# A change to a kernel

A Trainium2 kernel in Tile for eight cores. Each change is traced through the code before it is run; then its result is given, and at the end why.

## The inputs

From the reference program:

~~~python
kernel_name = 'mk_seq_preln_d1_jaxref_r4_1ec1fd'
~~~

The reference program's inputs, by name, type and shape, before any split over the cores:

~~~text
L0_attn_u: bfloat16 [2, 4096, 256]
L0_attn_W_in: bfloat16 [4640, 256]
L0_attn_conv_w: bfloat16 [4352, 4]
L0_attn_conv_b: bfloat16 [4352]
L0_attn_z_bias: bfloat16 [256]
L0_attn_D: bfloat16 [32]
L0_attn_W_out: bfloat16 [256, 256]
L0_ffn_weight: bfloat16 [256, 256]
L0_ffn_bias: bfloat16 [256]
L0_ffn_delta_w: bfloat16 [256, 8]
L0_ffn_delta_act: bfloat16 [1]
~~~

## The kernel

This version passes the check below. Lines that stand in the diff are not repeated here, as marked.

~~~python
import concourse.bass as bass
from concourse import mybir
from concourse.masks import make_identity
from concourse.kernels.custom_comms.mesh import tile_mesh_allgather_device
F32 = mybir.dt.float32
BF = mybir.dt.bfloat16
I32 = mybir.dt.int32
ACT = mybir.ActivationFunctionType
ALU = mybir.AluOpType
AX = mybir.AxisListType
PSUM = bass.MemoryType.PSUM
GROUPS = [list(range(8))]
HB = 4
RND = 6291456.0
EXPMASK = 0x7F800000
def input_shard_spec():
    return {}
def kernel(tc, ins, outs):
    nc = tc.nc
    u = ins["L0_attn_u"][:, :, :].rearrange("b l d -> (b l) d")
    W = ins["L0_attn_W_in"]
    cw = ins["L0_attn_conv_w"]
    cb = ins["L0_attn_conv_b"]
    out = outs[0][:, :, :].rearrange("b l d -> (b l) d")
    pid = nc.partition_id()
    V, S, T, G = nc.vector, nc.scalar, nc.tensor, nc.gpsimd
# ... lines 27 to 57 stand in the diff
            t = cp.tile([128, cols], BF, name=name)
            V.memset(t[:], fill_in)
            G.affine_select(out=t[:], in_=t[:], pattern=pattern, base=base, channel_multiplier=cm, compare_op=op, fill=fill)
            return t
        cumC = select("cumC", 128, 1.0, [[1, 128]], 0, -1, ALU.is_ge, 0.0)
# ... lines 63 to 85 stand in the diff
        m32 = cp.tile([128, 32], BF, name="m32")
        with nc.allow_low_precision("0/1 mask"):
            V.tensor_reduce(m32[:], idn[:].rearrange("p (g m) -> p m g", g=4), axis=AX.X, op=ALU.add)
        flag = cp.tile([128, 8], F32, name="flag")
        V.memset(flag[:], 1.0)
        V.memset(flag[:, 0:1], 0.0)
        V.memset(flag[:, 4:5], 0.0)
        hm = cp.tile([128, 1], F32, name="hm")
        V.tensor_copy(hm[:], flag[:, bass.ds(pid, 1)])
        uT = cp.tile([128, 2, HB + 1024], BF, name="uT")
        Xbd = cp.tile([128, 8, 2, 256], BF, name="Xbd")
        Xdd = mid.tile([128, 8, 2, 256], BF, name="Xdd")
        XD = cp.tile([128, 8, 256], BF, name="XD")
# ... lines 99 to 105 stand in the diff
        twod = cp.tile([128, 1], F32, name="twod")
# ... lines 107 to 134 stand in the diff
        def amax4(xd3, B4, mul):
            V.tensor_reduce(B4, xd3, axis=AX.X, op=ALU.max, apply_absolute_value=True)
            if mul is not None:
                V.tensor_scalar(B4, B4, mul, 1e-30, op0=ALU.mult, op1=ALU.max)
            else:
# ... lines 140 to 307 stand in the diff
            S.activation(th[:, 1:17], dw[:].rearrange("p a b -> p (a b)"), ACT.Tanh, scale=4.0)
# ... lines 309 to 321 stand in the diff
            wi = s0.tile([128, 16], F32, name="wi")
            S.activation(wd[:], th[:, 1:17], ACT.Exp, scale=LN2H)
            S.activation(wi[:], th[:, 1:17], ACT.Exp, scale=-LN2H)
            B4 = s0.tile([128, 16], F32, name="wB4")
            Wf3 = Wf[:].rearrange("p a (b k) -> p (a b) k", k=32)
            amax4(Wf3, B4[:], None)
            xw = s0.tile([128, 512], F32, name="xw")
            V.tensor_tensor(xw[:].rearrange("p (b k) -> p b k", k=32), Wf3, wi[:].unsqueeze(2).broadcast_to([128, 16, 32]), op=ALU.mult)
            qw = s0.tile([128, 512], BF, name="qw")
            fp4(s0, 512, xw[:], B4[:], qw[:])
# ... lines 332 to 355 stand in the diff
            G.tensor_tensor(tmp[:], Sin[:, 32 * q8:32 * q8 + 32].rearrange("p (q e) -> p q e", e=8).unsqueeze(3).broadcast_to([128, 4, 8, 16]),
# ... lines 357 to 387 stand in the diff
                        for ql in range(8):
                            q = 8 * k + ql
                            for r in range(2):
                                for c in range(2):
                                    tk = 128 * i + 64 * c
                                    T.matmul(pg[64 * c:64 * c + 64, r, ql, :], BT[64 * r:64 * r + 64, q, tk:tk + 64], CT[64 * r:64 * r + 64, q, tk:tk + 64], start=True, stop=True, tile_position=(64 * r, 64 * c))
# ... lines 394 to 420 stand in the diff
                    G.tensor_tensor(rs[:, 0:1], rs[:, 0:1], mhalf[:], op=ALU.pow)
# ... lines 422 to 442 stand in the diff
~~~

## The check

Each version is built for the chip and then run in the instruction-level simulator with its race detector on. The run must end, and the outputs must be finite and agree with the reference within bounds. A version can fail by a data race, a semaphore race, a deadlock, NaN or inf, wrong values, a read of memory that it has not written, or a refusal by the build. The simulator fills memory that was never written with NaN and refuses most reads of bytes that still belong to an earlier tile. Tile gives a tile its slot at its first write; tiles of one tag take their slots in the order in which the code first writes them, while other ready work may be reordered; a deadlock over slots is found when the kernel is built.

## Change 1, to the kernel above

~~~diff
--- before.py
+++ after.py
@@ -27,31 +27,53 @@
     from contextlib import ExitStack
     with ExitStack() as es:
         cp = es.enter_context(tc.tile_pool(name="const", bufs=1))
-        Rp = es.enter_context(tc.tile_pool(name="Rp", bufs=3))
-        U = cp.tile([128, 8, 256], BF, name="U")
-        for hh in range(2):
-            nc.sync.dma_start(out=U[:, 4 * hh:4 * hh + 4, :], in_=u[bass.ds(pid * 1024 + 512 * hh, 512), :].rearrange("(i p) d -> p i d", p=128))
-        Uh = cp.tile([128, 256], BF, name="Uh")
-        V.memset(Uh[:], 0.0)
-        nc.sync.dma_start(out=Uh[0:3, :], in_=u[bass.ds(((pid + 7) % 8) * 1024 + 1021, 3), :])
         mid_cm = tc.tile_pool(name="mid", bufs=1)
         mid = mid_cm.__enter__()
+        s2_cm = tc.tile_pool(name="s2", bufs=2, reuse_waits="tile")
+        s2 = s2_cm.__enter__()
         s1_cm = tc.tile_pool(name="s1", bufs=2)
         s1 = s1_cm.__enter__()
+        drp = es.enter_context(tc.tile_pool(name="drp", bufs=1, space=bass.MemoryType.DRAM))
+        U = cp.tile([128, 8, 256], BF, name="U")
+        Uh = s1.tile([128, 256], BF, name="Uh", bufs=1)
+        V.memset(Uh[:], 0.0)
         WT = cp.tile([128, 2, 4640], BF, name="WT")
         def load_w(r0, r1):
             nc.sync.dma_start_transpose(WT[:, :, r0:r1], W[r0:r1, :])
+        load_w(256, 768)
+        for hh in range(2):
+            S.dma_start(out=U[:, 4 * hh:4 * hh + 4, :], in_=u[bass.ds(pid * 1024 + 512 * hh, 512), :].rearrange("(i p) d -> p i d", p=128))
+        S.dma_start(out=Uh[0:3, :], in_=u[bass.ds(((pid + 7) % 8) * 1024 + 1021, 3), :])
+        load_w(4608, 4640)
+        cbn = s1.tile([32, 2, 64], BF, name="cbn", bufs=1)
+        for a in range(2):
+            nc.sync.dma_start(out=cbn[:, a, :], in_=cb[256:4352].rearrange("(G a g x) -> a G g x", G=8, a=2, g=4)[a])
+        load_w(768, 1280)
         load_w(0, 256)
-        load_w(4352, 4640)
+        load_w(1280, 2304)
+        load_w(2304, 4608)
         cwb = s1.tile([128, 256, 4], BF, name="cwb", bufs=1)
-        nc.gpsimd.dma_start(out=cwb[:], in_=cw[0:256, :].unsqueeze(0).broadcast_to([128, 256, 4]))
         wp = s1.tile([128, 8, 2, 8], BF, name="wp", bufs=1)
-        nc.gpsimd.dma_start(out=wp[:], in_=cw[256:4352, :].rearrange("(G a p o) t -> p G a (o t)", G=8, a=2, p=128, o=2), allow_slow_non_contiguous=True)
-        load_w(256, 768)
-        load_w(768, 2304)
-        load_w(2304, 4352)
+        cbx = cp.tile([1, 256], BF, name="cbx")
+        Dbc = cp.tile([128, 32], BF, name="Dbc")
+        WoT = cp.tile([128, 2, 256], BF, name="WoT")
+        zb = cp.tile([1, 256], BF, name="zb")
+        fb = cp.tile([1, 256], BF, name="fb")
+        Wf = mid.tile([128, 2, 256], BF, name="Wf")
+        dw = mid.tile([128, 2, 8], BF, name="dw")
+        da = mid.tile([128, 1], BF, name="da")
+        nc.sync.dma_start_transpose(WoT[:], ins["L0_attn_W_out"][:, :])
+        nc.sync.dma_start(out=zb[:], in_=ins["L0_attn_z_bias"][:].unsqueeze(0))
+        nc.sync.dma_start(out=fb[:], in_=ins["L0_ffn_bias"][:].unsqueeze(0))
+        nc.sync.dma_start(out=Wf[:], in_=ins["L0_ffn_weight"][:, :].rearrange("(a p) d -> p a d", p=128))
+        nc.sync.dma_start(out=dw[:], in_=ins["L0_ffn_delta_w"][:, :].rearrange("(a p) d -> p a d", p=128))
+        nc.sync.dma_start(out=da[:], in_=ins["L0_ffn_delta_act"][:].unsqueeze(0).broadcast_to([128, 1]))
         idn = cp.tile([128, 128], BF, name="idn")
         make_identity(nc, idn[:])
+        nc.gpsimd.dma_start(out=wp[:], in_=cw[256:4352, :].rearrange("(G a p o) t -> p G a (o t)", G=8, a=2, p=128, o=2), allow_slow_non_contiguous=True)
+        nc.gpsimd.dma_start(out=cwb[:], in_=cw[0:256, :].unsqueeze(0).broadcast_to([128, 256, 4]))
+        nc.gpsimd.dma_start(out=cbx[:], in_=cb[0:256].unsqueeze(0))
+        nc.gpsimd.dma_start(out=Dbc[:], in_=ins["L0_attn_D"][:].unsqueeze(0).broadcast_to([128, 32]))
         ones = cp.tile([1, 128], BF, name="ones")
         V.memset(ones[:], 1.0)
         def select(name, cols, fill_in, pattern, base, cm, op, fill):
@@ -63,23 +85,14 @@
         V.memset(cumC[0:64, 64:128], 0.0)
         sufC = select("sufC", 128, 1.0, [[-1, 128]], 0, 1, ALU.is_gt, 0.0)
         V.memset(sufC[64:128, 0:64], 0.0)
-        cbx = cp.tile([1, 256], BF, name="cbx")
-        nc.gpsimd.dma_start(out=cbx[:], in_=cb[0:256].unsqueeze(0))
-        Dbc = cp.tile([128, 32], BF, name="Dbc")
-        nc.gpsimd.dma_start(out=Dbc[:], in_=ins["L0_attn_D"][:].unsqueeze(0).broadcast_to([128, 32]))
-        cbn = s1.tile([32, 2, 64], BF, name="cbn", bufs=1)
-        for a in range(2):
-            nc.sync.dma_start(out=cbn[:, a, :], in_=cb[256:4352].rearrange("(G a g x) -> a G g x", G=8, a=2, g=4)[a])
         cbr = s1.tile([32, 2, 2, 32], BF, name="cbr", bufs=1)
         V.tensor_copy(cbr[:], cbn[:].rearrange("p a (k o) -> p a o k", o=2))
-        nsuf = cp.tile([128, 128], BF, name="nsuf")
-        V.tensor_scalar(nsuf[:], sufC[:], -1.0, None, op0=ALU.mult)
-        tri = cp.tile([128, 64], BF, name="tri")
+        tri = s1.tile([128, 64], BF, name="tri", bufs=1)
         V.tensor_copy(tri[0:64, :], cumC[0:64, 0:64])
         V.tensor_copy(tri[64:128, :], cumC[64:128, 64:128])
-        neg = cp.tile([128, 64], BF, name="neg")
+        neg = s1.tile([128, 64], BF, name="neg", bufs=1)
         V.tensor_scalar(neg[:], tri[:], -1.0, 30000.0, op0=ALU.add, op1=ALU.mult)
-        half = cp.tile([128, 2, 128], BF, name="half")
+        half = s1.tile([128, 2, 128], BF, name="half", bufs=1)
         V.memset(half[:], 0.0)
         V.memset(half[0:64, 0, :], 1.0)
         V.memset(half[64:128, 1, :], 1.0)
@@ -99,7 +112,7 @@
         BT = cp.tile([128, 16, 1024], BF, name="BT")
         CT = cp.tile([128, 16, 1024], BF, name="CT")
         E1 = cp.tile([128, 8, 32], F32, name="E1")
-        ds_ = cp.tile([128, 8, 32], F32, name="ds_")
+        ds_ = mid.tile([128, 8, 32], F32, name="ds_")
         A = cp.tile([128, 16, 17], F32, name="A")
         WqT = cp.tile([128, 2, 256], BF, name="WqT")
         gate = cp.tile([128, 8, 256], BF, name="gate")
@@ -107,28 +120,30 @@
         itwod = cp.tile([128, 1], F32, name="itwod")
         eps = cp.tile([128, 1], F32, name="eps")
         S2 = cp.tile([128, 16, 16, 16], BF, name="S2")
-        dth = cp.tile([128, 256], BF, name="dth")
+        CSX = cp.tile([128, 8, 128], BF, name="CSX")
+        CK = cp.tile([128, 32, 64], BF, name="CK")
+        F = cp.tile([128, 32, 64], BF, name="F")
+        ind = cp.tile([128, 16, 64], BF, name="ind")
         V.memset(eps[:], 1e-5)
-        mhalf = cp.tile([128, 1], F32, name="mhalf")
+        mhalf = s1.tile([128, 1], F32, name="mhalf")
         V.memset(mhalf[:], -0.5)
         S.preload_act_table_set("natural_log_exp_and_others")
         V.memset(A[:], 0.0)
         Dg = mid.tile([128, 8, 16, 32], BF, name="Dg")
-        G.memset(Xbd[:].bitcast(I32), 0)
         def fp4(wk, bsz, xd, B4, q):
             nb = bsz // 32
             B = wk.tile([128, nb], F32, name="qB")
             B6 = wk.tile([128, 2, nb], BF, name="qB6")
-            V.tensor_scalar(B[:], B4, 0.25, None, op0=ALU.mult)
+            V.tensor_scalar(B[:], B4, 0.25 * RND, None, op0=ALU.mult)
             V.tensor_scalar(B6[:, 0, :], B4, 1.5, None, op0=ALU.mult)
             V.tensor_scalar(B6[:, 1, :], B4, -1.5, None, op0=ALU.mult)
             p = wk.tile([128, bsz], F32, name="qp")
             V.tensor_scalar(p[:].bitcast(I32), xd.bitcast(I32), EXPMASK, None, op0=ALU.bitwise_and)
             p3 = p[:].rearrange("p (b k) -> p b k", k=32)
-            V.tensor_tensor(p3, p3, B[:].unsqueeze(2).broadcast_to([128, nb, 32]), op=ALU.max)
+            V.scalar_tensor_tensor(p3, p3, RND, B[:].unsqueeze(2).broadcast_to([128, nb, 32]), op0=ALU.mult, op1=ALU.max)
             s = wk.tile([128, bsz], F32, name="qs")
-            V.scalar_tensor_tensor(s[:], p[:], RND, xd, op0=ALU.mult, op1=ALU.add)
-            V.scalar_tensor_tensor(q, p[:], -RND, s[:], op0=ALU.mult, op1=ALU.add)
+            G.tensor_tensor(s[:], p[:], xd, op=ALU.add)
+            G.tensor_tensor(q, s[:], p[:], op=ALU.subtract)
             q3 = q.rearrange("p (b k) -> p b k", k=32)
             V.tensor_tensor(q3, q3, B6[:, 0, :].unsqueeze(2).broadcast_to([128, nb, 32]), op=ALU.min)
             V.tensor_tensor(q3, q3, B6[:, 1, :].unsqueeze(2).broadcast_to([128, nb, 32]), op=ALU.max)
@@ -140,168 +155,211 @@
                 V.tensor_scalar(B4, B4, 1e-30, None, op0=ALU.max)
             V.tensor_scalar(B4.bitcast(I32), B4.bitcast(I32), EXPMASK, None, op0=ALU.bitwise_and)
         cbq = cp.tile([128, 8, 4], F32, name="cbq")
-        with tc.tile_pool(name="ps1", bufs=1, space=PSUM) as ps:
-            mv = s1.tile([128, 9, 2], F32, name="mv", bufs=1)
-            rs = s1.tile([128, 9], F32, name="rs", bufs=1)
-            un = s1.tile([128, 9, 256], BF, name="un", bufs=1)
-            def ln1(lo, hi):
-                for i in range(lo, hi):
-                    src = U[:, i, :] if i < 8 else Uh[:]
-                    st = s1.tile([128, 6], F32, name="st")
-                    V.bn_stats(st[:], src)
-                    V.bn_aggr(mv[:, i, :], st[:])
-                S.activation(rs[:, lo:hi], mv[:, lo:hi, 1], ACT.Ln, bias=eps[:])
-                S.activation(rs[:, lo:hi], rs[:, lo:hi], ACT.Exp, scale=-0.5)
-                if hi == 9:
-                    V.tensor_tensor(rs[:, 8:9], rs[:, 8:9], hm[:], op=ALU.mult)
-                for i in range(lo, hi):
-                    src = U[:, i, :] if i < 8 else Uh[:]
-                    V.tensor_scalar(un[:, i, :], src, mv[:, i, 0:1], rs[:, i:i + 1], op0=ALU.subtract, op1=ALU.mult)
-                for i in range(lo, hi):
-                    tp = ps.tile([128, 2, 128], BF, name="tp", bufs=2)
-                    for h in range(2):
-                        T.transpose(tp[:, h, :], un[:, i, 128 * h:128 * h + 128], idn[:])
-                    if i == 8:
-                        S.activation(uT[:, :, HB - 3:HB], tp[:, :, 0:3], ACT.Copy)
-                    else:
-                        S.activation(uT[:, :, HB + 128 * i:HB + 128 * i + 128], tp[:], ACT.Copy)
-            ln1(0, 4)
-            ln1(4, 9)
-            Wx = s1.tile([128, 2, 4, 256], BF, name="Wx", bufs=1)
+        sv = cp.tile([128, 8, 4, 4], BF, name="sv")
+        ps_cm = tc.tile_pool(name="psA", bufs=1, space=PSUM, reuse_waits="tile")
+        ps = ps_cm.__enter__()
+        def big(dt_=F32, shape=(128, 2, 512)):
+            return ps.tile(list(shape), dt_, name="big", bufs=3)
+        def ms(shape, dt_=F32):
+            return ps.tile(list(shape), dt_, name="ms", bufs=2)
+        mv = s1.tile([128, 9, 2], F32, name="mv", bufs=1)
+        rs = s1.tile([128, 9, 2], F32, name="rs", bufs=1)
+        un = s1.tile([128, 9, 256], BF, name="un", bufs=1)
+        def ln1(lo, hi):
+            for i in range(lo, hi):
+                src = U[:, i, :] if i < 8 else Uh[:]
+                st = s1.tile([128, 6], F32, name="st", bufs=4)
+                V.bn_stats(st[:], src)
+                V.bn_aggr(mv[:, i, :], st[:])
+            S.activation(rs[:, lo:hi, 0], mv[:, lo:hi, 1], ACT.Ln, bias=eps[:])
+            S.activation(rs[:, lo:hi, 0], rs[:, lo:hi, 0], ACT.Exp, scale=-0.5)
+            if hi == 9:
+                V.tensor_tensor(rs[:, 8, 0:1], rs[:, 8, 0:1], hm[:], op=ALU.mult)
+            V.scalar_tensor_tensor(rs[:, lo:hi, 1], mv[:, lo:hi, 0], -1.0, rs[:, lo:hi, 0], op0=ALU.mult, op1=ALU.mult)
+            for i in range(lo, hi):
+                src = U[:, i, :] if i < 8 else Uh[:]
+                if i % 2 == 0:
+                    S.activation(un[:, i, :], src, ACT.Identity, scale=rs[:, i, 0:1], bias=rs[:, i, 1:2])
+                else:
+                    V.tensor_scalar(un[:, i, :], src, rs[:, i, 0:1], rs[:, i, 1:2], op0=ALU.mult, op1=ALU.add)
+            for i in range(lo, hi):
+                tp = ms([128, 2, 128], BF)
+                for h in range(2):
+                    T.transpose(tp[:, h, :], un[:, i, 128 * h:128 * h + 128], idn[:])
+                if i == 8:
+                    V.tensor_copy(uT[:, :, HB - 3:HB], tp[:, :, 0:3])
+                elif i % 2 == 0:
+                    V.tensor_copy(uT[:, :, HB + 128 * i:HB + 128 * i + 128], tp[:])
+                else:
+                    S.activation(uT[:, :, HB + 128 * i:HB + 128 * i + 128], tp[:], ACT.Copy)
+        ln1(0, 4)
+        ln1(4, 9)
+        V.tensor_copy(cbr[:], cbn[:].rearrange("p a (k o) -> p a o k", o=2))
+        tcb = ms([128, 2, 128], BF)
+        T.transpose(tcb[:, 0, 0:32], cbr[:].rearrange("p a o k -> p (a o k)"), idn[0:32, 0:32])
+        V.tensor_copy(cbq[:].rearrange("p a b -> p (a b)"), tcb[:, 0, 0:32])
+        def wsel(q8, h, j):
+            c0 = 256 + 512 * q8 + 256 * (j // 2)
+            return WT[:, h, c0 + j % 2:c0 + 256:2]
+        def halo(q8s):
+            hal = ms([128, 8, 4, 4])
+            for q8 in q8s:
+                for j in range(4):
+                    for h in range(2):
+                        T.matmul(hal[:, q8, j, 0:3], wsel(q8, h, j), uT[:, h, HB - 3:HB], start=h == 0, stop=h == 1)
+            sl = slice(q8s[0], q8s[-1] + 1)
+            V.tensor_copy(sv[:, sl, :, 0:3], hal[:, sl, :, 0:3])
+        def dgen(q8):
+            G.tensor_tensor(Dg[:, q8], wp[:, q8].rearrange("p a t -> p (a t)").unsqueeze(2).broadcast_to([128, 16, 32]),
+                            m32[:].unsqueeze(1).broadcast_to([128, 16, 32]), op=ALU.mult)
+        def project(q8, b, dst):
+            raw = s2.tile([128, 4, HB + 512], BF, name="raw", bufs=3)
+            t0 = HB + 512 * b
+            G.tensor_copy(raw[:, :, HB - 3:HB], sv[:, q8, :, 0:3])
+            for a in range(2):
+                pr = big()
+                for o in range(2):
+                    for h in range(2):
+                        T.matmul(pr[:, o, :], wsel(q8, h, 2 * a + o), uT[:, h, t0:t0 + 512], start=h == 0, stop=h == 1)
+                S.activation(raw[:, 2 * a:2 * a + 2, HB:HB + 512], pr[:], ACT.Copy)
+            if b == 0:
+                G.tensor_copy(sv[:, q8, :, 0:3], raw[:, :, HB + 509:HB + 512])
+            cv = [big(), big()]
+            for k in range(4):
+                for g in range(4):
+                    for j in range(4):
+                        sl = slice(32 * g, 32 * g + 32)
+                        T.matmul(cv[g // 2][32 * j:32 * j + 32, g % 2, :], Dg[sl, q8, 4 * j + k, :], raw[sl, j, HB - 3 + k:HB - 3 + k + 512], start=k == 0, stop=k == 3, tile_position=(32 * g, 32 * j))
+            for gg in range(2):
+                V.tensor_tensor(dst[:, (4 * q8) % 16 + 2 * gg:(4 * q8) % 16 + 2 * gg + 2, 512 * b:512 * b + 512], cv[gg][:],
+                                cbq[:, q8, 2 * gg:2 * gg + 2].unsqueeze(2).broadcast_to([128, 2, 512]), op=ALU.add)
+        halo([0])
+        dgen(0)
+        project(0, 0, BT)
+        project(0, 1, BT)
+        pdt = ms([128, 8, 32])
+        for i in range(8):
             for h in range(2):
-                V.tensor_tensor(Wx[:, h], WT[:, h, 0:256].unsqueeze(1).broadcast_to([128, 4, 256]), cwb[:].rearrange("p c t -> p t c"), op=ALU.mult)
-            pdt = ps.tile([128, 8, 32], F32, name="pdt")
-            for i in range(8):
+                T.matmul(pdt[:, i, :], uT[:, h, HB + 128 * i:HB + 128 * i + 128], WT[:, h, 4608:4640], start=h == 0, stop=h == 1)
+        ab = s1.tile([128, 8, 32], F32, name="ab", bufs=1)
+        mx = s1.tile([128, 8, 32], F32, name="mx", bufs=1)
+        V.tensor_scalar(mx[:], pdt[:], 0.0, None, op0=ALU.max)
+        V.scalar_tensor_tensor(ab[:], mx[:], -2.0, pdt[:], op0=ALU.mult, op1=ALU.add)
+        S.activation(ab[:], ab[:], ACT.Exp)
+        S.activation(ab[:], ab[:], ACT.Ln, bias=1.0)
+        dt = ab
+        V.tensor_tensor(dt[:], mx[:], ab[:], op=ALU.add)
+        dth = s1.tile([128, 8, 2, 32], BF, name="dth", bufs=1)
+        dtl = s1.tile([128, 8, 2, 32], BF, name="dtl", bufs=1)
+        dt2 = dt[:].unsqueeze(2).broadcast_to([128, 8, 2, 32])
+        V.tensor_copy(dth[:], dt2)
+        V.tensor_tensor(dtl[:], dt2, dth[:], op=ALU.subtract)
+        pcs = ms([128, 2, 8, 32])
+        for k, lh in enumerate((cumC, sufC)):
+            T.matmul(pcs[:, k], lh[:], dth[:, :, 0, :], start=True, stop=False)
+            T.matmul(pcs[:, k], lh[:], dtl[:, :, 0, :], start=False, stop=True)
+        S.activation(E1[:], pcs[:, 0], ACT.Exp, scale=-1.0)
+        S.activation(ds_[:], pcs[:, 1], ACT.Exp, scale=-1.0)
+        ptot = ms([128, 2, 8, 32])
+        for r in range(2):
+            T.matmul(ptot[:, r], half[:, r, :], dth[:, :, 0, :], start=True, stop=False)
+            T.matmul(ptot[:, r], half[:, r, :], dtl[:, :, 0, :], start=False, stop=True)
+        for hp in range(2):
+            for r in range(2):
+                S.activation(A[64 * hp:64 * hp + 64, :, 1 + r:17:2].rearrange("p (G g) i -> p G g i", G=4),
+                             ptot[64 * hp:64 * hp + 64, r].rearrange("p i (G r g) -> p r G g i", G=4, r=2)[:, hp], ACT.Exp, scale=-1.0)
+        Wx = s1.tile([128, 2, 4, 256], BF, name="Wx", bufs=1)
+        for h in range(2):
+            V.tensor_tensor(Wx[:, h], WT[:, h, 0:256].unsqueeze(1).broadcast_to([128, 4, 256]), cwb[:].rearrange("p c t -> p t c"), op=ALU.mult)
+        G.memset(Xbd[:].bitcast(I32), 0)
+        def xtile(i):
+            px = ms([128, 256])
+            n = 0
+            for k in range(4):
                 for h in range(2):
-                    T.matmul(pdt[:, i, :], uT[:, h, HB + 128 * i:HB + 128 * i + 128], WT[:, h, 4608:4640], start=h == 0, stop=h == 1)
-            ab = s1.tile([128, 256], F32, name="ab", bufs=1)
-            mx = s1.tile([128, 256], F32, name="mx", bufs=1)
-            V.tensor_scalar(mx[:], pdt[:].rearrange("p a b -> p (a b)"), 0.0, None, op0=ALU.max)
-            V.scalar_tensor_tensor(ab[:], mx[:], -2.0, pdt[:].rearrange("p a b -> p (a b)"), op0=ALU.mult, op1=ALU.add)
-            S.activation(ab[:], ab[:], ACT.Exp)
-            S.activation(ab[:], ab[:], ACT.Ln, bias=1.0)
-            dt = s1.tile([128, 256], F32, name="dt", bufs=1)
-            V.tensor_tensor(dt[:], mx[:], ab[:], op=ALU.add)
-            dtl = s1.tile([128, 256], BF, name="dtl", bufs=1)
-            V.tensor_copy(dth[:], dt[:])
-            V.tensor_tensor(dtl[:], dt[:], dth[:], op=ALU.subtract)
-            pcs = ps.tile([128, 2, 256], F32, name="pcs")
-            for k, lh in enumerate((cumC, sufC)):
-                T.matmul(pcs[:, k, :], lh[:], dth[:], start=True, stop=False)
-                T.matmul(pcs[:, k, :], lh[:], dtl[:], start=False, stop=True)
-            S.activation(E1[:].rearrange("p a b -> p (a b)"), pcs[:, 0, :], ACT.Exp, scale=-1.0)
-            S.activation(ds_[:].rearrange("p a b -> p (a b)"), pcs[:, 1, :], ACT.Exp, scale=-1.0)
-            ptot = ps.tile([128, 2, 8, 32], F32, name="ptot")
-            for r in range(2):
-                T.matmul(ptot[:, r].rearrange("p a b -> p (a b)"), half[:, r, :], dth[:], start=True, stop=False)
-                T.matmul(ptot[:, r].rearrange("p a b -> p (a b)"), half[:, r, :], dtl[:], start=False, stop=True)
-            for hp in range(2):
-                for r in range(2):
-                    for q8 in range(4):
-                        S.activation(A[64 * hp:64 * hp + 64, 4 * q8:4 * q8 + 4, 1 + r:17:2],
-                                     ptot[64 * hp:64 * hp + 64, r, :, 8 * q8 + 4 * hp:8 * q8 + 4 * hp + 4].rearrange("p i g -> p g i"), ACT.Exp, scale=-1.0)
-            tcb = ps.tile([128, 2, 128], BF, name="tp", bufs=2)
-            T.transpose(tcb[:, 0, 0:32], cbr[:].rearrange("p a o k -> p (a o k)"), idn[0:32, 0:32])
-            V.tensor_copy(cbq[:].rearrange("p a b -> p (a b)"), tcb[:, 0, 0:32])
-            for q in range(8):
-                G.tensor_tensor(Dg[:, q], wp[:, q].rearrange("p a t -> p (a t)").unsqueeze(2).broadcast_to([128, 16, 32]),
-                                m32[:].unsqueeze(1).broadcast_to([128, 16, 32]), op=ALU.mult)
-            for i in range(8):
-                px = ps.tile([128, 256], F32, name="px", bufs=2)
-                n = 0
-                for k in range(4):
-                    for h in range(2):
-                        c0 = HB + 128 * i - 3 + k
-                        T.matmul(px[:], uT[:, h, c0:c0 + 128], Wx[:, h, k, :], start=n == 0, stop=False)
-                        n += 1
-                T.matmul(px[:], ones[:], cbx[:], start=False, stop=True)
-                for c in range(2):
-                    S.activation(Xbd[64 * c:64 * c + 64, i, c, :], px[64 * c:64 * c + 64, :], ACT.Copy)
-                V.tensor_tensor(XD[:, i, :].rearrange("p (h e) -> p h e", e=8), px[:].rearrange("p (h e) -> p h e", e=8),
-                                Dbc[:].unsqueeze(2).broadcast_to([128, 32, 8]), op=ALU.mult)
-                for c in range(2):
-                    G.tensor_tensor(Xdd[:, i, c].rearrange("p (h e) -> p h e", e=8), Xbd[:, i, c].rearrange("p (h e) -> p h e", e=8),
-                                    ds_[:, i, :].unsqueeze(2).broadcast_to([128, 32, 8]), op=ALU.mult)
-        s1_cm.__exit__(None, None, None)
-        ps2_cm = tc.tile_pool(name="ps2", bufs=1, space=PSUM, reuse_waits="tile")
-        ps = ps2_cm.__enter__()
-        s2_cm = tc.tile_pool(name="s2", bufs=2, reuse_waits="tile")
-        s2 = s2_cm.__enter__()
-        def project(q8, dst):
-            raw = s2.tile([128, 4, HB + 1024], BF, name="raw")
-            ch = 256 + 512 * q8
-            wsel = [[WT[:, h, ch + 256 * (j // 2) + j % 2:ch + 256 * (j // 2) + 256:2] for j in range(4)] for h in range(2)]
-            hal = ps.tile([128, 4, 4], F32, name="ms", bufs=1)
-            for j in range(4):
-                for h in range(2):
-                    T.matmul(hal[:, j, 0:3], wsel[h][j], uT[:, h, HB - 3:HB], start=h == 0, stop=h == 1)
-            V.tensor_copy(raw[:, :, HB - 3:HB], hal[:, :, 0:3])
-            for b in range(2):
-                t0 = HB + 512 * b
-                for j in range(4):
-                    pr = ps.tile([128, 512], F32, name="pr", bufs=3)
-                    for h in range(2):
-                        T.matmul(pr[:], wsel[h][j], uT[:, h, t0:t0 + 512], start=h == 0, stop=h == 1)
-                    S.activation(raw[:, j, t0:t0 + 512], pr[:], ACT.Copy)
-                cv = ps.tile([128, 4, 512], F32, name="cv", bufs=1)
-                for k in range(4):
-                    for g in range(4):
-                        for j in range(4):
-                            sl = slice(32 * g, 32 * g + 32)
-                            T.matmul(cv[32 * j:32 * j + 32, g, :], Dg[sl, q8, 4 * j + k, :], raw[sl, j, t0 - 3 + k:t0 - 3 + k + 512], start=k == 0, stop=k == 3, tile_position=(32 * g, 32 * j))
-                for g in range(4):
-                    o = dst[:, (4 * q8) % 16 + g, 512 * b:512 * b + 512]
-                    if g == 0:
-                        S.activation(o, cv[:, g, :], ACT.Identity, bias=cbq[:, q8, g:g + 1])
-                    else:
-                        V.tensor_scalar(o, cv[:, g, :], cbq[:, q8, g:g + 1], None, op0=ALU.add)
-        O = mid.tile([128, 16, 8, 17], F32, name="O")
+                    c0 = HB + 128 * i - 3 + k
+                    T.matmul(px[:], uT[:, h, c0:c0 + 128], Wx[:, h, k, :], start=n == 0, stop=False)
+                    n += 1
+            T.matmul(px[:], ones[:], cbx[:], start=False, stop=True)
+            for c in range(2):
+                S.activation(Xbd[64 * c:64 * c + 64, i, c, :], px[64 * c:64 * c + 64, :], ACT.Copy)
+            V.tensor_tensor(XD[:, i, :].rearrange("p (h e) -> p h e", e=8), px[:].rearrange("p (h e) -> p h e", e=8),
+                            Dbc[:].unsqueeze(2).broadcast_to([128, 32, 8]), op=ALU.mult)
+            for c in range(2):
+                G.tensor_tensor(Xdd[:, i, c].rearrange("p (h e) -> p h e", e=8), Xbd[:, i, c].rearrange("p (h e) -> p h e", e=8),
+                                ds_[:, i, :].unsqueeze(2).broadcast_to([128, 32, 8]), op=ALU.mult)
+        O = mid.tile([128, 16, 8, 16], F32, name="O")
+        halo([1, 2, 3])
+        dgen(1)
+        for i in range(4):
+            xtile(i)
+        project(1, 0, BT)
+        project(1, 1, BT)
+        for i in range(4, 8):
+            xtile(i)
+        dgen(2)
+        dgen(3)
+        ct = big()
+        for i in range(8):
+            T.matmul(ct[0:64, i // 4, 128 * (i % 4):128 * (i % 4) + 128], dth[:, i].rearrange("p a h -> p (a h)"), cumC[:], start=True, stop=False)
+            T.matmul(ct[0:64, i // 4, 128 * (i % 4):128 * (i % 4) + 128], dtl[:, i].rearrange("p a h -> p (a h)"), cumC[:], start=False, stop=True)
+        ctv = ct[:].rearrange("p a b -> p (a b)")
+        cxv = CSX[:].rearrange("p i t -> p (i t)")
+        S.activation(cxv[0:64], ctv[0:64], ACT.Copy)
+        V.tensor_tensor(cxv[32:64], ctv[32:64], cxv[32:64], op=ALU.subtract)
+        G.tensor_copy(cxv[64:128].rearrange("p (c s) -> p c s", s=64), idn[64:128, 64:128].unsqueeze(1).broadcast_to([64, 16, 64]))
+        G.tensor_copy(CK[0:64], m32[0:64].unsqueeze(2).broadcast_to([64, 32, 64]))
+        G.tensor_copy(CK[64:128], neg[64:128].unsqueeze(1).broadcast_to([64, 32, 64]))
+        V.memset(F[:], 0.0)
+        G.memset(ind[:], -1.0)
+        G.affine_select(out=ind[:], in_=ind[:], pattern=[[-2, 16], [0, 64]], base=0, channel_multiplier=1, compare_op=ALU.is_ge, fill=0.0)
+        G.affine_select(out=ind[:], in_=ind[:], pattern=[[2, 16], [0, 64]], base=1, channel_multiplier=-1, compare_op=ALU.is_ge, fill=0.0)
+        csd = drp.tile([64, 1024], BF, name="csd")
+        nc.sync.dma_start(out=csd[:], in_=cxv[0:64])
+        for hl in range(2):
+            nc.sync.dma_start(out=F[hl:32:2], in_=csd[32 * hl:32 * hl + 32].rearrange("h (c l) -> c h l", l=64))
         def states(q8):
-            pst = ps.tile([128, 4, 16, 8], F32, name="ms", bufs=1)
+            pst = ms([128, 4, 8, 16])
             for ql in range(4):
-                bt = mid.tile([128, 8, 128], BF, name="bt", bufs=4)
+                bt = mid.tile([128, 8, 128], BF, name="bt", bufs=3)
                 nc.sync.dma_start_transpose(bt[:], BT[:, 4 * q8 + ql, :])
                 for i in range(8):
                     for hp in range(2):
                         hd = 8 * q8 + 4 * hp + ql
-                        T.matmul(pst[64 * hp:64 * hp + 64, ql, 2 * i:2 * i + 2, :], bt[:, i, 64 * hp:64 * hp + 64],
+                        T.matmul(pst[64 * hp:64 * hp + 64, ql, :, 2 * i:2 * i + 2].rearrange("p e c -> p c e"), bt[:, i, 64 * hp:64 * hp + 64],
                                  Xdd[:, i, :, hd * 8:hd * 8 + 8], start=True, stop=True, tile_position=(0, 64 * hp))
-            Bv = mid.tile([128, 4, 8, 17], F32, name="Bv", bufs=1)
-            V.memset(Bv[:, :, :, 0:1], 0.0)
-            V.tensor_copy(Bv[:, :, :, 1:17], pst[:].rearrange("p q c e -> p q e c"))
-            Ax = mid.tile([128, 4, 8, 17], F32, name="Ax", bufs=1)
-            G.tensor_copy(Ax[:], A[:, 4 * q8:4 * q8 + 4].unsqueeze(2).broadcast_to([128, 4, 8, 17]))
+            Ax = mid.tile([128, 4, 8, 16], F32, name="Ax", bufs=1)
+            G.tensor_copy(Ax[:], A[:, 4 * q8:4 * q8 + 4, 1:17].unsqueeze(2).broadcast_to([128, 4, 8, 16]))
+            G.memset(Ax[:, :, :, 0:1], 0.0)
             V.tensor_tensor_scan(O[:, 4 * q8:4 * q8 + 4].rearrange("p q e c -> p (q e c)"), Ax[:].rearrange("p q e c -> p (q e c)"),
-                                 Bv[:].rearrange("p q e c -> p (q e c)"), 0.0, op0=ALU.mult, op1=ALU.add)
-        for q8 in range(4):
-            project(q8, BT)
-            if q8 > 0:
-                states(q8 - 1)
+                                 pst[:].rearrange("p q e c -> p (q e c)"), 0.0, op0=ALU.mult, op1=ALU.add)
+        project(2, 0, BT)
+        project(2, 1, BT)
+        states(0)
+        halo([4, 5, 6, 7])
+        project(3, 0, BT)
+        project(3, 1, BT)
+        states(1)
+        for q8 in range(4, 8):
+            dgen(q8)
+        states(2)
         states(3)
+        s1_cm.__exit__(None, None, None)
         one0 = mid.tile([128, 16, 17], F32, name="one0")
         V.memset(one0[:], 0.0)
         V.memset(one0[:, :, 0:1], 1.0)
         CD = mid.tile([128, 16, 17], F32, name="CD")
         V.tensor_tensor_scan(CD[:].rearrange("p q c -> p (q c)"), A[:].rearrange("p q c -> p (q c)"), one0[:].rearrange("p q c -> p (q c)"), 0.0, op0=ALU.mult, op1=ALU.add)
         ex = mid.tile([128, 144], F32, name="ex")
-        V.tensor_copy(ex[:, 0:128].rearrange("p (q e) -> p q e", e=8), O[:, :, :, 16])
+        V.tensor_copy(ex[:, 0:128].rearrange("p (q e) -> p q e", e=8), O[:, :, :, 15])
         V.tensor_copy(ex[:, 128:144], CD[:, :, 16])
         exg = mid.tile([128, 8, 144], F32, name="exg")
         tile_mesh_allgather_device(tc, exg[:], ex[:], "R p f -> S p R f", replica_groups=GROUPS)
-        project(4, CT)
-        WoT = cp.tile([128, 2, 256], BF, name="WoT")
-        zb = cp.tile([1, 256], BF, name="zb")
-        fb = cp.tile([1, 256], BF, name="fb")
+        project(4, 0, CT)
+        project(4, 1, CT)
+        project(5, 0, CT)
+        project(5, 1, CT)
         with tc.tile_pool(name="s0", bufs=1, reuse_waits="tile") as s0:
-            nc.sync.dma_start_transpose(WoT[:], ins["L0_attn_W_out"][:, :])
-            nc.sync.dma_start(out=zb[:], in_=ins["L0_attn_z_bias"][:].unsqueeze(0))
-            nc.sync.dma_start(out=fb[:], in_=ins["L0_ffn_bias"][:].unsqueeze(0))
-            Wf = s0.tile([128, 2, 256], BF, name="Wf")
-            nc.sync.dma_start(out=Wf[:], in_=ins["L0_ffn_weight"][:, :].rearrange("(a p) d -> p a d", p=128))
-            dw = s0.tile([128, 2, 8], BF, name="dw")
-            nc.sync.dma_start(out=dw[:], in_=ins["L0_ffn_delta_w"][:, :].rearrange("(a p) d -> p a d", p=128))
-            da = s0.tile([128, 1], BF, name="da")
-            nc.sync.dma_start(out=da[:], in_=ins["L0_ffn_delta_act"][:].unsqueeze(0).broadcast_to([128, 1]))
             V.tensor_scalar(WoT[:], WoT[:], 0.5, None, op0=ALU.mult)
             th = s0.tile([128, 17], F32, name="th")
             S.activation(th[:, 0:1], da[:], ACT.Tanh, scale=4.0)
@@ -309,13 +367,12 @@
             LN2H = 0.34657359027997264
             for i in range(8):
                 c0 = HB + 128 * i
-                pz = ps.tile([128, 256], F32, name="ms", bufs=1)
+                pz = ms([128, 256])
                 for h in range(2):
                     T.matmul(pz[:], uT[:, h, c0:c0 + 128], WT[:, h, 4352:4608], start=h == 0, stop=False)
                 T.matmul(pz[:], ones[:], zb[:], start=False, stop=True)
-                tz = s0.tile([128, 256], BF, name="thz", bufs=2)
-                S.activation(tz[:], pz[:], ACT.Tanh, scale=0.5)
-                V.scalar_tensor_tensor(gate[:, i, :], tz[:], 1.0, pz[:], op0=ALU.add, op1=ALU.mult)
+                S.activation(gate[:, i, :], pz[:], ACT.Tanh, scale=0.5)
+                V.scalar_tensor_tensor(gate[:, i, :], gate[:, i, :], 1.0, pz[:], op0=ALU.add, op1=ALU.mult)
             S.activation(twod[:], th[:, 0:1], ACT.Exp, scale=LN2H)
             S.activation(itwod[:], th[:, 0:1], ACT.Exp, scale=-LN2H)
             wd = s0.tile([128, 16], F32, name="wd")
@@ -332,24 +389,23 @@
             q3 = qw[:].rearrange("p (b k) -> p b k", k=32)
             V.tensor_tensor(q3, q3, wd[:].unsqueeze(2).broadcast_to([128, 16, 32]), op=ALU.mult)
             for h in range(2):
-                tp = ps.tile([128, 2, 128], BF, name="ms", bufs=1)
+                tp = ms([128, 2, 128], BF)
                 for a in range(2):
                     T.transpose(tp[:, a, :], qw[:, 256 * a + 128 * h:256 * a + 128 * h + 128], idn[:])
                 V.tensor_scalar(WqT[:, h, :], tp[:].rearrange("p a b -> p (a b)"), twod[:], None, op0=ALU.mult)
-        for q8 in range(5, 8):
-            project(q8, CT)
-        Pn = mid.tile([128, 8, 128], F32, name="Pn")
-        G.memset(Pn[:], 0.0)
+        for q8 in (6, 7):
+            for b in range(2):
+                project(q8, b, CT)
         G.memset(S2[:].bitcast(I32), 0)
         eg = exg[:].rearrange("p (b r) f -> p b r f", b=2)
-        pn = Pn[:].rearrange("p (b r) f -> p b r f", b=2)
-        G.tensor_copy(pn[:, :, 1, :], eg[:, :, 0, 0:128])
         for k in (1, 2):
-            G.tensor_tensor(pn[:, :, k + 1, :].rearrange("p b (q e) -> p b q e", e=8), pn[:, :, k, :].rearrange("p b (q e) -> p b q e", e=8),
+            tm = mid.tile([128, 2, 16, 8], F32, name="tm")
+            G.tensor_tensor(tm[:], eg[:, :, k - 1, 0:128].rearrange("p b (q e) -> p b q e", e=8),
                             eg[:, :, k, 128:144].unsqueeze(3).broadcast_to([128, 2, 16, 8]), op=ALU.mult)
-            G.tensor_tensor(pn[:, :, k + 1, :], pn[:, :, k + 1, :], eg[:, :, k, 0:128], op=ALU.add)
+            G.tensor_tensor(eg[:, :, k, 0:128], eg[:, :, k, 0:128], tm[:].rearrange("p b q e -> p b (q e)"), op=ALU.add)
         Sin = mid.tile([128, 128], F32, name="Sin")
-        G.tensor_copy(Sin[:].unsqueeze(1), Pn[:, bass.ds(pid, 1), :])
+        G.tensor_copy(Sin[:].unsqueeze(1), exg[:, bass.ds((pid + 7) % 8, 1), 0:128])
+        G.tensor_scalar(Sin[:], Sin[:], hm[:], None, op0=ALU.mult)
         for q8 in range(4):
             tmp = mid.tile([128, 4, 8, 16], F32, name="tmpS", bufs=1)
             sl = slice(4 * q8, 4 * q8 + 4)
@@ -357,31 +413,28 @@
                             CD[:, sl, 0:16].unsqueeze(2).broadcast_to([128, 4, 8, 16]), op=ALU.mult)
             for hp in range(2):
                 hs = slice(64 * hp, 64 * hp + 64)
-                V.tensor_tensor(S2[hs, :, sl, 8 * hp:8 * hp + 8].rearrange("p c q e -> p q e c"), tmp[hs], O[hs, sl, :, 0:16], op=ALU.add)
+                V.tensor_copy(S2[hs, 0, sl, 8 * hp:8 * hp + 8], tmp[hs, :, :, 0])
+                V.tensor_tensor(S2[hs, 1:16, sl, 8 * hp:8 * hp + 8].rearrange("p c q e -> p q e c"), tmp[hs, :, :, 1:16], O[hs, sl, :, 0:15], op=ALU.add)
         s2_cm.__exit__(None, None, None)
-        ps2_cm.__exit__(None, None, None)
+        ps_cm.__exit__(None, None, None)
         mid_cm.__exit__(None, None, None)
-        with tc.tile_pool(name="ps5", bufs=1, space=PSUM, reuse_waits="tile") as ps, tc.tile_pool(name="s5", bufs=2, reuse_waits="tile") as s5:
+        with tc.tile_pool(name="ps5", bufs=1, space=PSUM, reuse_waits="tile") as ps, tc.tile_pool(name="s5", bufs=3, reuse_waits="tile") as s5:
             ogs = [s5.tile([128, 8, 256], BF, name="og%d" % i, bufs=1) for i in range(8)]
             with tc.collective(replica_groups=GROUPS, shared_outs=[o[:] for o in ogs], sems=8) as cc:
                 for i in range(8):
-                    yo = ps.tile([128, 256], F32, name="yo")
+                    yb = ps.tile([128, 2, 256], F32, name="yb", bufs=2)
+                    yo = yb[:, 0, :]
                     for q in range(16):
                         for c in range(2):
-                            T.matmul(yo[64 * c:64 * c + 64, :].rearrange("p (G r g e) -> p G g r e", G=4, r=2, g=4)[:, q // 4, q % 4], CT[:, q, 128 * i + 64 * c:128 * i + 64 * c + 64], S2[:, 2 * i + c, q, :], start=True, stop=True, tile_position=(0, 64 * c))
+                            T.matmul(yb[64 * c:64 * c + 64, 0, :].rearrange("p (G r g e) -> p G g r e", G=4, r=2, g=4)[:, q // 4, q % 4], CT[:, q, 128 * i + 64 * c:128 * i + 64 * c + 64], S2[:, 2 * i + c, q, :], start=True, stop=True, tile_position=(0, 64 * c))
                     t1 = s5.tile([128, 256], BF, name="t1")
-                    V.tensor_tensor(t1[:].rearrange("p (h e) -> p h e", e=8), yo[:].rearrange("p (h e) -> p h e", e=8), E1[:, i, :].unsqueeze(2).broadcast_to([128, 32, 8]), op=ALU.mult)
+                    V.tensor_tensor(t1[:].rearrange("p (h e) -> p h e", e=8), yo.rearrange("p (h e) -> p h e", e=8), E1[:, i, :].unsqueeze(2).broadcast_to([128, 32, 8]), op=ALU.mult)
                     Ms = []
                     for k in range(2):
-                        R = Rp.tile([128, 2, 8, 64], BF, name="R")
-                        for r in range(2):
-                            G.tensor_tensor(R[:, r].rearrange("p (G g) l -> p G g l", g=4),
-                                            dth[:].rearrange("p (i G r g) -> p i r G g", i=8, G=4, r=2)[:, i, r, 2 * k:2 * k + 2].unsqueeze(3).broadcast_to([128, 2, 4, 64]),
-                                            tri[:].unsqueeze(1).unsqueeze(1).broadcast_to([128, 2, 4, 64]), op=ALU.mult)
                         pl = ps.tile([128, 2, 8, 64], F32, name="pgg", bufs=2)
                         for r in range(2):
-                            T.matmul(pl[:, r], nsuf[:], R[:, r], start=True, stop=False)
-                            T.matmul(pl[:, r], idn[:], neg[:].unsqueeze(1).broadcast_to([128, 8, 64]), start=False, stop=True)
+                            for lh, rh, f in ((CSX[:, i, :], CK, 0), (ind[:].rearrange("p c s -> p (c s)")[:, 128 * i:128 * i + 128], F, 1)):
+                                T.matmul(pl[:, r].rearrange("p (G g) l -> p G g l", g=4), lh, rh[:].rearrange("p (G r g) l -> p r G g l", G=4, r=2)[:, r, 2 * k:2 * k + 2], start=f == 0, stop=f == 1)
                         L = s5.tile([128, 2, 8, 64], BF, name="L")
                         S.activation(L[:], pl[:], ACT.Exp)
                         pg = ps.tile([128, 2, 8, 64], F32, name="pgg", bufs=2)
@@ -394,27 +447,29 @@
                         M = s5.tile([128, 2, 8, 64], BF, name="M")
                         V.tensor_tensor(M[:], pg[:], L[:], op=ALU.mult)
                         Ms.append(M)
-                    yd = ps.tile([128, 256], F32, name="yo")
-                    T.matmul(yd[:], idn[:], XD[:, i, :], start=True, stop=False, skip_group_check=True)
-                    T.matmul(yd[:], idn[:], t1[:], start=False, stop=False, skip_group_check=True)
+                    yd = yb[:, 1, :]
+                    T.matmul(yd, idn[:], XD[:, i, :], start=True, stop=False, skip_group_check=True)
+                    T.matmul(yd, idn[:], t1[:], start=False, stop=False, skip_group_check=True)
                     for h in range(32):
                         q, r = 4 * (h // 8) + h % 4, (h // 4) % 2
                         for c in range(2):
-                            T.matmul(yd[64 * c:64 * c + 64, 8 * h:8 * h + 8], Ms[q // 8][:, r, q % 8, :], Xbd[:, i, c, 8 * h:8 * h + 8], start=False, stop=(h == 31), skip_group_check=True, tile_position=(0, 64 * c))
+                            T.matmul(yb[64 * c:64 * c + 64, 1, 8 * h:8 * h + 8], Ms[q // 8][:, r, q % 8, :], Xbd[:, i, c, 8 * h:8 * h + 8], start=False, stop=(h == 31), skip_group_check=True, tile_position=(0, 64 * c))
                     yg = s5.tile([128, 256], BF, name="yg")
-                    V.tensor_tensor(yg[:], yd[:], gate[:, i, :], op=ALU.mult)
-                    tp = ps.tile([128, 2, 128], BF, name="tp")
+                    V.tensor_tensor(yg[:], yd, gate[:, i, :], op=ALU.mult)
+                    pb = ps.tile([128, 2, 256], F32, name="pb", bufs=2)
+                    po = pb[:, 0, :]
+                    tt = pb[:, 1, :].bitcast(BF).rearrange("p (a h t) -> p a h t", a=2, h=2)
+                    tp = tt[:, 0]
                     for h in range(2):
                         T.transpose(tp[:, h, :], yg[:, 128 * h:128 * h + 128], idn[:])
                     ygT = s5.tile([128, 2, 128], BF, name="ygT")
-                    S.activation(ygT[:], tp[:], ACT.Copy)
-                    po = ps.tile([128, 256], F32, name="po", bufs=2)
-                    for h in range(2):
-                        T.matmul(po[:], ygT[:, h, :], WoT[:, h, :], start=h == 0, stop=False, skip_group_check=True)
-                    T.matmul(po[:], idn[:], U[:, i, :], start=False, stop=True, skip_group_check=True)
+                    S.activation(ygT[:], tp, ACT.Copy)
+                    for h in range(2):
+                        T.matmul(po, ygT[:, h, :], WoT[:, h, :], start=h == 0, stop=False, skip_group_check=True)
+                    T.matmul(po, idn[:], U[:, i, :], start=False, stop=True, skip_group_check=True)
                     st = s5.tile([128, 6], F32, name="st")
                     mv = s5.tile([128, 2], F32, name="mv")
-                    V.bn_stats(st[:], po[:])
+                    V.bn_stats(st[:], po)
                     V.bn_aggr(mv[:], st[:])
                     rs = s5.tile([128, 2], F32, name="rs")
                     V.tensor_scalar(rs[:, 0:1], mv[:, 1:2], 1e-5, None, op0=ALU.add)
@@ -422,21 +477,21 @@
                     V.tensor_tensor(rs[:, 0:1], rs[:, 0:1], itwod[:], op=ALU.mult)
                     V.scalar_tensor_tensor(rs[:, 1:2], mv[:, 0:1], -1.0, rs[:, 0:1], op0=ALU.mult, op1=ALU.mult)
                     xd = s5.tile([128, 256], F32, name="xd")
-                    S.activation(xd[:], po[:], ACT.Identity, scale=rs[:, 0:1], bias=rs[:, 1:2])
+                    S.activation(xd[:], po, ACT.Identity, scale=rs[:, 0:1], bias=rs[:, 1:2])
                     B4 = s5.tile([128, 8], F32, name="B4")
                     amax4(xd[:].rearrange("p (b k) -> p b k", k=32), B4[:], twod[:])
                     qq = s5.tile([128, 256], BF, name="qq")
                     fp4(s5, 256, xd[:], B4[:], qq[:])
-                    tq = ps.tile([128, 2, 128], BF, name="tp")
+                    tq = tt[:, 1]
                     for h in range(2):
                         T.transpose(tq[:, h, :], qq[:, 128 * h:128 * h + 128], idn[:])
                     qT = s5.tile([128, 2, 128], BF, name="qT")
-                    S.activation(qT[:], tq[:], ACT.Copy)
-                    for h in range(2):
-                        T.matmul(po[:], qT[:, h, :], WqT[:, h, :], start=False, stop=False, skip_group_check=True)
-                    T.matmul(po[:], ones[:], fb[:], start=False, stop=True, skip_group_check=True)
+                    S.activation(qT[:], tq, ACT.Copy)
+                    for h in range(2):
+                        T.matmul(po, qT[:, h, :], WqT[:, h, :], start=False, stop=False, skip_group_check=True)
+                    T.matmul(po, ones[:], fb[:], start=False, stop=True, skip_group_check=True)
                     ob = s5.tile([128, 256], BF, name="ob")
-                    S.activation(ob[:], po[:], ACT.Copy)
+                    S.activation(ob[:], po, ACT.Copy)
                     inc = cc.remote_dma_broadcast_einops(ogs[i][:], ob[:], remote_sem=cc.sems[i], repeat="R p f -> S p R f")
                     cc.wait_inc(cc.sems[i], inc, acquire=[ogs[i][:]])
                     nc.sync.dma_start(out=out.rearrange("(r i p) d -> i p r d", r=8, p=128)[i], in_=ogs[i][:])
~~~

### Trace

1. The hunks, in order.
- Pools: `Rp` goes. `mid`, then `s2`, then `s1` open up front, and a DRAM pool `drp` is added. `Uh`, `cbn`, `tri`, `neg`, `half` sit in `s1`; `Wf`, `dw`, `da` in `mid`. The loads are reordered.
- Constants: `nsuf` goes and `ds_` moves to `mid`. `dth` leaves `cp`. `CSX`, `CK`, `F`, `ind`, `sv` are new. `mhalf` goes from `cp` to `s1`.
- `fp4`: RND is folded into `p`, and two operations move to GpSimd.
- First phase: one PSUM pool with `big` (3 slots) and `ms` (2 slots). LN, halo, projection, x tiles and states are rewritten, and the `csd` round trip is new. `O` shrinks to 16 columns. `s1` closes after `states(3)`.
- `s0`: `pz` and `tp` use `ms`; `tz` is folded into `gate`.
- Carry: `Pn` goes; the prefix is formed in `exg`, and `Sin` is masked by `hm`.
- Last loop: `yb` holds `yo` and `yd`; `pb` holds `po` and both transposes; `s5` has 3 slots. The decay comes from `CSX`/`CK` and `ind`/`F`.

2. PSUM space. `big` is 2×512 fp32 = 4 KiB, two banks, so three slots take 6; `ms` takes 2, making 8. The largest `ms` users, `pst` 4·8·16 = 512, and `pcs` and `ptot` 2·8·32 = 512, fill one bank each. In the last loop `yb` takes 2, `pgg` 2×2 = 4 and `pb` 2: again 8. Closed by the count.

3. Do four `big` tiles per projection over three slots block? For a=0 and a=1, `pr` takes slots 0 and 1, each released by its ScalarE copy. `cv[0]` takes slot 2 and `cv[1]` slot 0 once the first copy is done. The copies into `raw` need neither `cv`. No cycle.

4. Scan indices. The old form had a zero column, then column c+1. Now `G.memset(Ax[:, :, :, 0:1], 0.0)` makes column 0 equal to the first contribution, and column c is the state after chunk c. The export reads `O[:, :, :, 15]`. `S2` chunk 0 takes only `tmp`, chunk 1 takes `O` column 0, and chunk 15 takes column 14. All agree with the old 17-column form.

5. Carry. For k=1, `eg[1]` becomes eg[0]·D1+eg[1]; for k=2, eg[2] becomes eg[1]·D2+eg[2]. Core 1 reads index 0, core 3 reads index 2, and core 7 reads 6. Cores 0 and 4 read 7 and 3, which `hm` multiplies by 0. Same recurrence as `Pn`.

6. `fp4`. `p` is RND times the masked exponent, with `B` equal to 0.25·RND·B4 as the floor. Then s = p + xd and q = s − p. RND is 1.5·2^22 and the other factors are powers of two, so the rounding grid is unchanged. GpSimd touches only SBUF here. Closed.

7. Decay. `CSX` rows 0–31 hold the high part of the cumulative sum, 32–63 the low part, and 64–127 repeat the lower-right identity block. `CK` supplies `m32` and `neg` against them. `ind` row 2c+hl is −1 over chunk c (rows 0–31), and `F[hl:32:2]` holds one part, high for hl=0 and low for hl=1, with chunk c in row 2c+hl. At i=7, columns 896–1023 lie inside `ind`. `V.memset(F[:], 0.0)` covers rows 32–127. The sum is cs[s] − cs[l] + mask. Closed.

8. Which `s1` tiles are named after `s1_cm.__exit__(None, None, None)`? `tri` is read only for `neg`; `neg` last for `CK`; `half` last for `ptot`; `dth` and `dtl` last for `ct`; `cbn` and `cbr` for `cbq`; `wp` last in `dgen(7)`, printed before the exit; `cwb` for `Wx`; `Uh` in `ln1(4, 9)`. These all close before the exit. `mhalf` remains.

9. `mhalf = s1.tile([128, 1], F32, name="mhalf")` is written once by `V.memset(mhalf[:], -0.5)`. Its reader is the unchanged line `G.tensor_tensor(rs[:, 0:1], rs[:, 0:1], mhalf[:], op=ALU.pow)` in the last loop, run for i=0 to 7, well after `s1` and even `mid` are closed. No printed line rebinds the name. Is its memory reused meanwhile? `s1` is the top pool above `s2`, so `s0` opens on the space it gave up. Ahead of `mhalf`, `s1` names about 512+256+2048+256+256+128+128+512 = 4096 bytes per partition. `s0` holds small tiles, `xw` 2048, `qw` 1024, and `qp` and `qs` 2048 each, over 7 KiB, so a tile such as `qp` covers that offset if slots follow naming order.

10. What does that do at the build? A tile's release depends on all its accessors, so `mhalf` is released only after the eighth `pow`. The `s0` tile over it waits for that release. That tile feeds `qw`, and `qw` feeds `WqT`. In the last loop `pb` has two slots: the `pow` of i=2 needs `po` in a slot released after i=0's final `T.matmul(po, qT[:, h, :], WqT[:, h, :], ...)` and its copy. So `pow` at i=7 needs `WqT`, `WqT` needs the `s0` tile, and that tile needs `pow` at i=7. The circle closes. Were the space handed over without that wait, the first `pow` would read another tile's bytes.

11. A second place: `pb` is 2 KiB, one bank, with `po` in its first half and `tq` in the second. The order is `po` group, `tq` transposes, then matmuls into `po` with `start=False`. The Trainium skill's PSUM page says a transpose of 2-byte elements clears the bank's written bits as a group's first matmul does. The first FFN matmul would then overwrite the residual in `po` rather than add, giving finite wrong numbers. That needs a run to show.

12. `yb` shares a bank too, but `yo` is finished before `yd` starts and is only read afterwards, so cleared bits cost it nothing.

13. Forecast: failure. `mhalf` outliving its pool is met first, at the build, as a circle over space between `s0` and the last loop; a read of foreign bytes is the next likeliest form. The lost residual in `pb` would come only later, in a run.

Verdict before the run: it deadlocks (chance of passing: 4 in 100).

### Result

The version deadlocked.

~~~text
concourse.bass_interp.DeadlockException: Deadlock detected!
Core 0, ins I-1546, BassTilePoolBoundary (release boundary of pool s1) from kernel.py::347 deadlocked waiting for instruction I-3276, InstTensorTensor from kernel.py::476 to complete in instruction I-1546
Core 0, ins I-1546, BassTilePoolBoundary (release boundary of pool s1) from kernel.py::347 deadlocked waiting for instruction I-4220, InstTensorTensor from kernel.py::476 to complete in instruction I-1546
Core 0, ins I-1546, BassTilePoolBoundary (release boundary o
~~~

## Trying a fix

Steps 9 and 10 found it: `mhalf` outlives `s1`. The message's I-1546 is the boundary of `s1` at line 347; I-3276 and I-4220 are `pow` instructions at line 476. The message is cut. The tile needs a pool open through the last loop, as `cp` is.

~~~diff
--- before.py
+++ after.py
@@ -126,5 +126,5 @@
         ind = cp.tile([128, 16, 64], BF, name="ind")
         V.memset(eps[:], 1e-5)
-        mhalf = s1.tile([128, 1], F32, name="mhalf")
+        mhalf = cp.tile([128, 1], F32, name="mhalf")
         V.memset(mhalf[:], -0.5)
         S.preload_act_table_set("natural_log_exp_and_others")
~~~

With `mhalf` in `cp`, every printed reader of an `s1` tile stands before `s1_cm.__exit__(None, None, None)`, so its boundary no longer waits for the last loop. `cp` grows by one 4-byte column, padded, which is a small risk to the space total. The larger risk is step 11: `tq` shares a bank with `po`, and a cleared bit would lose the residual and give wrong values. That keeps the chance well below certain. Chance of passing: 76 in 100.

The patched version gave wrong values.

~~~text
AssertionError: relative error 9.989573e-01 > 2e-2
assert 0.9989572781435268 < 0.02
~~~

### A second try, on top of the first

The deadlock is gone, so the first cause held; the fault that it hid, the one in step 11, now shows. The relative error of 0.9989573 against 2e-2 fits a lost addend rather than rounding. `po` is `pb[:, 0, :]` and `tq` lies in `pb[:, 1, :]`, one 2 KiB bank. The `po` group ends with U added; then both transposes into `tq` clear the bank's written bits. The first `T.matmul(po, qT[:, h, :], WqT[:, h, :], start=False, ...)` therefore overwrites the sum, and h=1 and `fb` add onto that. The line placing `tt` in `pb` set it off. A repair can use a bank with no sum still to be extended. All 8 are taken, but the `yo` half of `yb` is dead after `t1`, and `yd` is read by `yg` before either transpose.

~~~diff
--- before.py
+++ after.py
@@ -459,5 +459,5 @@
                     pb = ps.tile([128, 2, 256], F32, name="pb", bufs=2)
                     po = pb[:, 0, :]
-                    tt = pb[:, 1, :].bitcast(BF).rearrange("p (a h t) -> p a h t", a=2, h=2)
+                    tt = yb[:, 0, :].bitcast(BF).rearrange("p (a h t) -> p a h t", a=2, h=2)
                     tp = tt[:, 0]
                     for h in range(2):
~~~

No transpose now touches the bank of `po`, so its bits survive into the FFN matmuls. `tp` and `tq` take 512 bytes each, exactly the 1 KiB of `yo`, and the total stays at 8 banks. `yb` is held until `qT`, but iteration i needs nothing from i+2, so two slots form no circle. The next `yb` group starts with start=True. The remaining risk is another value fault behind this one, since the message does not locate the error. Chance of passing: 86 in 100.

The patched version passed the check.

The run confirms the patch, without a chip run: with `tp` and `tq` in the dead `yo` half of `yb`, the values agree within bounds. It cures the lost sum. What it gives up is some slack: a `yb` slot is now held until `qT` is copied, and half of each `pb` slot lies unused.

## Why change 1 failed

Two rules decide the case. The first is that a tile's release depends on all its accessors and that the boundary of its pool waits for that release; this comes from the message and the language's release rule. Before the change `mhalf` lived in `cp`, open to the end. Which later work closes the circle is not shown: likely the pools that take the freed space, `s0` (which feeds `WqT`) or `s5` (which holds `rs`).

The second rule is from the Trainium skill's PSUM page: a transpose of 2-byte elements clears the written bits of the whole bank in the quadrants it writes, whatever its own columns, and a matmul with `start=False` overwrites where the bit is clear. Here nothing reports this; only the comparison with the reference does. Before the change `po` and `tp` were separate PSUM tiles, each padded to a bank, so the sum in `po` kept its bits across `tq`.

On a chip. The build stops while the instructions are being ordered, so no program exists and nothing reaches a chip.

The trace in hindsight. The forecast was right, and steps 8 to 10 reached the cause of the deadlock. Step 10's return path, through an `s0` tile over the offset, rests on a guess at slot placement; the message shows a wait at the pool boundary itself.

Step 11 was borne out: once the deadlock was gone the run gave wrong values, and moving `tt` alone out of the bank of `po` made the patched version pass. Step 13 also had the order of the two faults right. The bank of `yb` could take the transposes because `t1` has read `yo`, and `yg` has read the finished `yd`, before either transpose runs.

To carry over. When a constant moves from a pool that stays open to one closed early, look for every later reader of its name, unchanged lines included. A read after the close makes that pool's release boundary wait on later work. When PSUM tiles are merged into one bank, check that no transpose, and no matmul with `start=True` of another group, writes the same quadrants there between the matmuls of a sum that is still to be extended.
